# A change to a kernel

A Trainium2 kernel in raw Bass for eight cores. Each change is traced through the code before it is run; then its result is given, and at the end why.

## The inputs

From the reference program:

~~~python
kernel_name = 'mk_recurrent_d1_jaxref_1024_3e0338'
def setup_inputs(seed: int = 0):
    np.random.seed(seed)
    _w = jnp.asarray
    def _L0_attn_setup():
        import jax, jax.numpy as jnp
        import numpy as np
        B, S, D = (8, 2048, 1024)
        key = jax.random.key(seed)
        k1, k2, k3, k4 = jax.random.split(key, 4)
        return {'hidden_states': jax.random.normal(k1, (B, S, D), dtype=jnp.float32), 'w_dec_attn': jax.random.normal(k2, (D, D), dtype=jnp.float32), 'w_out': jax.random.normal(k3, (D, 2 * D), dtype=jnp.float32) * 0.02, 'b_out': jnp.zeros((D,), dtype=jnp.float32)}
    _L0_attn_in = _L0_attn_setup()
    def _L0_ffn_setup():
        import jax, jax.numpy as jnp
        import numpy as np
        HIDDEN = 1024
        INTER = 4096
        N_EXPERTS = 8
        TOP_K = 2
        INIT_STD = 0.02
        key = jax.random.key(seed)
        ks = jax.random.split(key, 6)
        x = jax.random.normal(ks[0], (2, 1024, HIDDEN), dtype=jnp.float32)
        Wg = jax.random.normal(ks[1], (N_EXPERTS, HIDDEN), dtype=jnp.float32) * INIT_STD
        W1 = jax.random.normal(ks[2], (N_EXPERTS, HIDDEN, INTER), dtype=jnp.float32) * INIT_STD
        b1 = jnp.zeros((N_EXPERTS, INTER), dtype=jnp.float32)
        W2 = jax.random.normal(ks[3], (N_EXPERTS, INTER, HIDDEN), dtype=jnp.float32) * INIT_STD
        b2 = jnp.zeros((N_EXPERTS, HIDDEN), dtype=jnp.float32)
        return {'x': x, 'Wg': Wg, 'W1': W1, 'b1': b1, 'W2': W2, 'b2': b2}
    _L0_ffn_in = _L0_ffn_setup()
    _d = {
        "L0_attn_hidden_states": _L0_attn_in["hidden_states"],
        "L0_attn_w_dec_attn": _L0_attn_in["w_dec_attn"],
        "L0_attn_w_out": _L0_attn_in["w_out"],
        "L0_attn_b_out": _L0_attn_in["b_out"],
        "L0_ffn_Wg": _L0_ffn_in["Wg"],
        "L0_ffn_W1": _L0_ffn_in["W1"],
        "L0_ffn_b1": _L0_ffn_in["b1"],
        "L0_ffn_W2": _L0_ffn_in["W2"],
        "L0_ffn_b2": _L0_ffn_in["b2"],
    }
    _x0 = _d["L0_attn_hidden_states"]
    _d["L0_attn_hidden_states"] = jax.random.normal(jax.random.fold_in(jax.random.key(seed), 1), (2, 8192, 1024), dtype=_x0.dtype)
    del _x0
    return _d
~~~

## The kernel

This version passes the check below. Parts that the changes do not touch are left out, as marked.

~~~python
from contextlib import ExitStack
import numpy as np
import ml_dtypes
import concourse.bass as bass
import concourse.mybir as mybir
from concourse.bass_utils import run_bass_kernel_spmd
F32 = mybir.dt.float32
BF16 = mybir.dt.bfloat16
I32 = mybir.dt.int32
U8 = mybir.dt.uint8
AF = mybir.ActivationFunctionType
ALU = mybir.AluOpType
AX = mybir.AxisListType
D = 1024
NE = 8
S = 8192
TQ = 2048
NQT = 16
NEG = -3.0e38
KB = 1024
NB = 24
WID = [128 if b % 3 == 1 else 256 for b in range(NB)]
TILE0 = [sum(WID[:b]) // 128 for b in range(NB + 1)]
NTILE = TILE0[NB]
NSLOT = NTILE * 128
NPC = 32
NWROW = NE * 16 * 128
UNITS = [(c2, qt) for c2 in range(8) for qt in range(2 * c2, NQT)]
NU = len(UNITS)
PAIR_U0 = [min(u for u in range(NU) if UNITS[u][0] == c) for c in range(8)] + [NU]
def n_chunks(u):
    c2, qt = UNITS[u]
    return 1 if qt == 2 * c2 else 2
# ... lines 34 to 52 stand in the diff
    d_w1, d_w2 = din("W1r", [NWROW + 128, 2048]), din("W2r", [NWROW + 128, 2048])
    d_b1, d_b2 = din("b1T", [128, 256]), din("b2", [NE, D])
    d_idb = din("ident_bf", [128, 128], BF16)
    d_cb = din("cnst_bf", [128, 256], BF16)
# ... lines 57 to 64 stand in the diff
            return e(nc.semaphore(name))
        rA = e(nc.sbuf_tensor("rA", [128, 32 * KB], U8))
        rB = e(nc.sbuf_tensor("rB", [128, 32 * KB], U8))
        rC = e(nc.sbuf_tensor("rC", [128, 64 * KB], U8))
        rD = e(nc.sbuf_tensor("rD", [128, 64 * KB], U8))
        idb = e(nc.sbuf_tensor("idb", [128, 128], BF16))
        cb = e(nc.sbuf_tensor("cb", [128, 256], BF16))
        cf = e(nc.sbuf_tensor("cf", [128, 64], F32))
# ... lines 73 to 79 left out
        pbuf = e(nc.sbuf_tensor("pbuf", [128, 2 * 1024], BF16))
# ... lines 81 to 84 left out
        widx = e(nc.sbuf_tensor("widx", [128, NB * 16], I32))
# ... lines 86 to 91 stand in the diff
        q_fm = part(rB, 0, 32 * KB, BF16)
        ctx = part(rC, 0, 64 * KB, F32)
# ... lines 94 to 136 stand in the diff
        psK = e(nc.psum_tensor("psK", [128, 1024], BF16))
# ... lines 138 to 151 stand in the diff
        t_s, t_p, t_pv = sem("t_s"), sem("t_p"), sem("t_pv")
# ... lines 153 to 160 stand in the diff
        a_e, a_p, a_h, a_ta, a_si = sem("a_e"), sem("a_p"), sem("a_h"), sem("a_ta"), sem("a_si")
        block = e(nc.Block())
        @block.sync
        def _(sp):
# ... lines 165 to 223 stand in the diff
                    sp.dma_start(out=d_ctx[qt * 128:(qt + 1) * 128, :], in_=cnb[:, :]).then_inc(o_ctx, 16)
            def load_f(qt):
                sl = qt % 4
                sp.dma_start(out=f_xT[sl], in_=d_xT[:, qt * 1024:(qt + 1) * 1024]).then_inc(l_f[sl], 16)
                sp.dma_start(out=f_ctx[sl], in_=d_ctx[qt * 128:(qt + 1) * 128, :]).then_inc(l_f[sl], 16)
            def load_fx(qt):
                sp.dma_start(out=f_x[qt % 4], in_=d_xq[qt * 128:(qt + 1) * 128, :]).then_inc(l_fx[qt % 4], 16)
            for b in range(NB):
                if b + 2 < NB:
                    load_xg(b + 2)
# ... lines 234 to 241 stand in the diff
                        load_fx(qt)
                for n in range(TILE0[b], TILE0[b + 1]):
                    sp.wait_ge(v_o, n + 1)
                    sp.dma_start(out=d_os[n * 128:(n + 1) * 128, :], in_=ost[n % 4]).then_inc(o_os[n % 4], 16)
            for qt in range(NQT):
# ... lines 247 to 253 left out
                sp.wait_ge(v_out, qt + 1)
                sp.dma_start(out=d_y[qt * 128:(qt + 1) * 128, :], in_=f_x[sl]).then_inc(o_y[sl], 16)
            for sl in range(4):
                sp.wait_ge(o_y[sl], 16 * 4)
        @block.gpsimd
        def _(g):
            last_slot, last_w = g.to_reg(NSLOT - 1), g.to_reg(NWROW - 1)
# ... lines 261 to 267 stand in the diff
                for sl in (slot1, slot2):
                    g.indirect_dma_start(
                        out=d_xs, out_offset=bass.IndirectOffsetOnAxis(ap=sl[:, tt:tt + 1], axis=0),
                        in_=xn_tm[:, tt * 1024:(tt + 1) * 1024], in_offset=None,
                        bounds_check=last_slot).then_inc(o_sc, 16)
# ... lines 273 to 279 stand in the diff
                    out=ring[k], out_offset=None, in_=d_w1 if k < 16 else d_w2,
                    in_offset=bass.IndirectOffsetOnAxis(ap=widx[:, j:j + 1], axis=0),
                    bounds_check=last_w, oob_is_err=False).then_inc(l_w[k], 16)
# ... lines 283 to 298 stand in the diff
                        fetch(b + 1, k)
                    if b:
                        g.wait_ge(t_w, (b - 1) * 16 + k + 1)
# ... lines 302 to 311 stand in the diff
            for qt in range(NQT):
# ... lines 313 to 319 left out
        @block.tensor
# ... lines 321 to 342 stand in the diff
                    t.wait_ge(v_xT, 4 * ts + 4)
# ... lines 344 to 353 left out
                elif n < 16:
                    if n == 12:
                        t.wait_ge(l_wg, 16)
                    for qt in range(4 * (n - 12), 4 * (n - 12) + 4):
                        t.wait_ge(v_xT, qt + 1)
                        for fc in range(8):
                            x = t.matmul(psX[:, qt * 8:(qt + 1) * 8],
# ... lines 361 to 394 stand in the diff
                t.wait_ge(a_e, u + 1)
# ... lines 396 to 401 left out
            def pv(u):
                c2, qt = UNITS[u]
                nk = 4 * n_chunks(u)
                t.wait_ge(a_p, u + 1)
# ... lines 406 to 417 stand in the diff
            scores(0, 0)
# ... lines 419 to 433 left out
            def first(b, ich):
# ... lines 435 to 440 left out
                if m >= 2:
# ... lines 442 to 447 stand in the diff
                                 xg[b % 2][:, fc * wid:(fc + 1) * wid], start=(fc == 0), stop=(fc == 7))
                x.then_inc(t_h, 1)
            def second(b, ich):
# ... lines 451 to 453 left out
                t.wait_ge(a_h, b * 32 + ich + 1)
# ... lines 455 to 468 left out
                if ich % 2 == 1:
                    x.then_inc(t_w, 1)
            for ich in range(32):
# ... lines 472 to 477 stand in the diff
                        second(b, i - 2)
            def turn_c(qt):
                sl = qt % 2
                t.wait_ge(l_f[qt % 4], 32 * (qt // 4 + 1))
# ... lines 482 to 488 stand in the diff
                x.then_inc(t_cT, 1)
# ... lines 490 to 496 stand in the diff
                if qt >= 2:
# ... lines 498 to 521 left out
        def _(v):
            steps = [0]
            def step(inst):
                inst.then_inc(v_step, 1)
                steps[0] += 1
                v.wait_ge(v_step, steps[0])
            def stat(i):
                so = (i % 4) * 16
                sl, turn = xs_at(i)
                v.wait_ge(l_x[sl], 16 * turn)
                if i >= 4:
                    v.wait_ge(a_xn, i - 3)
                step(v.bn_stats(stats[:, so:so + 6], xst[xs_at(i)[0]][:, 0:512]))
                step(v.bn_stats(stats[:, so + 6:so + 12], xst[xs_at(i)[0]][:, 512:1024]))
                step(v.bn_aggr(stats[:, so + 12:so + 14], stats[:, so:so + 12]))
# ... lines 537 to 561 stand in the diff
                return a.rearrange("p (t e) -> p t e", e=8)
            def by_t(a):
                return a.unsqueeze(2).to_broadcast([128, 16, 8])
            L, eq, oh1, oh2, L2, pos, cnt, incl, base = (arr(k) for k in range(9))
            oh = rt[:, 256:512].rearrange("p (t e) -> p t e", e=8)
            col = rt[:, 1280:1536]
            m1, r1, m2, r2, d12, ex = (col[:, k * 16:(k + 1) * 16] for k in range(6))
            slots, n_t, n_p, odd = col[:, 96:128], col[:, 128:136], col[:, 136:144], col[:, 144:152]
            over, over_to, ebf2 = col[:, 152:160], col[:, 184:192], col[:, 160:184]
            wide = rt[:, 1536:1920]
            last, over2, free, nth = wide[:, 0:8], wide[:, 8:16], wide[:, 16:56], wide[:, 56:96]
# ... lines 573 to 582 stand in the diff
            step(v.tensor_copy(L, psX[:, 0:128]))
# ... lines 584 to 590 left out
            step(v.scalar_tensor_tensor(L2, oh1, -1.0e30, L, ALU.mult, ALU.add))
# ... lines 592 to 604 stand in the diff
            step(v.tensor_tensor_scan(incl, rst, cnt, 0.0, ALU.mult, ALU.add))
            step(v.tensor_tensor(base, incl, cnt, ALU.subtract))
# ... lines 607 to 612 stand in the diff
                return a.unsqueeze(2).to_broadcast([128, n, m])
            def cols_of(a, n, m):
                return a.unsqueeze(1).to_broadcast([128, n, m])
# ... lines 616 to 658 left out
            step(v.tensor_tensor(tmp, place, tile, ALU.subtract))
# ... lines 660 to 692 stand in the diff
                sc = psS[:, (u % 2) * 1024:(u % 2) * 1024 + 512 * n_chunks(u)]
                v.wait_ge(t_s, u + 1)
# ... lines 695 to 701 left out
                else:
                    v.scalar_tensor_tensor(nm[:, k:k + 1], mx, -1.0, nm[:, k - 1:k], ALU.mult, ALU.min).then_inc(v_nm, 1)
            def rescale(u):
                c2, qt = UNITS[u]
                k = qt * 8 + c2
# ... lines 707 to 716 stand in the diff
                if is_last(u):
# ... lines 718 to 725 left out
                    v.tensor_scalar_mul(cnb[:, :], c_t, lsum[:, 8:9]).then_inc(v_cn, 1)
            v.wait_ge(l_k, 4 * 16)
            softmax(0)
            for u in range(NU):
                new = key_tiles(u - 1) if u else []
                for i in new[0:1]:
# ... lines 732 to 737 stand in the diff
                    stat(i)
# ... lines 739 to 741 left out
            def b1_of(b):
# ... lines 743 to 748 left out
                v.reduce_sum(b1s[:, (b % 3) * 32:(b % 3 + 1) * 32], b1tmp.rearrange("p (i e) -> p i e", e=8),
                             axis=AX.X).then_inc(v_b1, 1)
# ... lines 751 to 755 left out
            for b in range(NB):
                if b + 2 < NB:
                    b1_of(b + 2)
                for k in range(WID[b] // 128):
# ... lines 760 to 762 left out
                    else:
# ... lines 764 to 777 stand in the diff
                sl, sf = qt % 2, qt % 4
# ... lines 779 to 794 left out
        def _(s):
            steps = [0]
            def step(inst):
                inst.then_inc(a_step, 1)
                steps[0] += 1
                s.wait_ge(a_step, steps[0])
            def norm(i):
                so = (i % 4) * 16
                var, neg, nb = stats[:, so + 13:so + 14], stats[:, so + 12:so + 13], stats[:, so + 14:so + 15]
                s.wait_ge(v_var, i + 1)
                step(s.activation(var, var, AF.Ln, bias=eps))
                step(s.activation(var, var, AF.Exp, scale=-0.5))
                step(s.activation(nb, neg, AF.Identity, scale=var))
# ... lines 808 to 834 stand in the diff
# ... lines 835 to 849 left out
            for u in range(NU):
# ... lines 851 to 853 left out
                for i in key_tiles(u):
                    norm(i)
# ... lines 856 to 862 stand in the diff
                    s.wait_ge(t_w, (b - 1) * 16)
                for ich in range(32):
                    s.wait_ge(t_h, b * 32 + ich + 1)
                    s.activation(h_sb[b % 2][:, ich * WID[b]:(ich + 1) * WID[b]], HB[ich % 2][:, 0:WID[b]], AF.Gelu,
                                 bias=b1s[:, (b % 3) * 32 + ich:(b % 3) * 32 + ich + 1]).then_inc(a_h, 1)
            s.wait_ge(t_w, NB * 16)
# ... lines 869 to 877 left out
def _host_inputs(inputs):
    def arr(name):
        return np.ascontiguousarray(np.asarray(inputs[name]), dtype=np.float32)
# ... lines 881 to 886 left out
    cf = np.zeros((128, 496), dtype=np.float32)
# ... lines 888 to 918 left out
# ... lines 919 to 929 stand in the diff
# ... lines 930 to 942 left out
~~~

## The check

Each version is built for the chip and then run in the instruction-level simulator with its race detector on. The run must end, and the outputs must be finite and agree with the reference within bounds. A version can fail by a data race, a semaphore race, a deadlock, NaN or inf, wrong values, a read of memory that it has not written, or a refusal by the build. The simulator fills memory that was never written with NaN and refuses most reads of bytes that still belong to an earlier tile.

## Change 1, to the kernel above

~~~diff
--- before.py
+++ after.py
@@ -34,19 +34,31 @@
 def is_last(u):
     c2, qt = UNITS[u]
     return qt // 2 == c2
+def _plan():
+    order, unit = [(c, j) for c in range(2) for j in (1, 2, 3)], [-1] * 6
+    of7 = [(c, j) for c in (14, 15) for j in (1, 2, 3)]
+    for p in range(7):
+        u0, n = PAIR_U0[p], 16 - 2 * p
+        if p < 6:
+            order += [(c, j) for c in (2 * p + 2, 2 * p + 3) for j in (1, 2, 3)]
+            unit += [u0 + i * (n - 2) // 6 for i in range(6)]
+        if p >= 4:
+            order += of7[2 * (p - 4):2 * (p - 4) + 2]
+            unit += [u0 + (n - 2 if p < 6 else 0) + i for i in range(2)]
+    return order, unit
+ORDER, BEGIN = _plan()
+NFIRST = NQT + 6
+NXT = NQT + len(ORDER)
+READY = [NQT + 1 + max(i for i, (c, _) in enumerate(ORDER) if c // 2 == p) for p in range(8)]
 def key_tiles(u):
-    c2, qt = UNITS[u]
-    if c2 == 7:
-        return []
-    nun = 16 - 2 * c2
-    return [16 + (c2 + 1) * 8 + i for i in range(8) if i * (nun - 2) // 8 == u - PAIR_U0[c2]]
+    return [NQT + i for i, at in enumerate(BEGIN) if at == u]
 def build_nc():
     nc = bass.Bass("TRN2", target_bir_lowering=False)
     def din(name, shape, dt=F32):
         return nc.dram_tensor(name, shape, dt, kind="ExternalInput").ap()
     def scratch(name, shape, dt=BF16):
         return nc.dram_tensor(name, shape, dt, kind="Internal").ap()
-    d_xq, d_xk = din("xq", [TQ, D]), din("xk", [S, D])
+    d_xq, d_xk = din("xq", [TQ, D]), din("xk", [S - TQ, D])
     d_mask = din("masks", [2, 128, 512], BF16)
     d_wdec, d_wout = din("w_dec", [8, 128, D]), din("w_out", [16, 128, D])
     d_bout, d_wg = din("b_out", [1, D]), din("WgT", [128, 64])
@@ -57,8 +69,8 @@
     d_cf = din("cnst_f", [128, 496])
     d_y = nc.dram_tensor("y", [TQ, D], F32, kind="ExternalOutput").ap()
     d_xs, d_os = scratch("x_sorted", [NSLOT, D]), scratch("o_sorted", [NSLOT, D])
-    d_xT, d_ctx = scratch("xT_own", [128, NQT * D]), scratch("ctx_own", [TQ, D])
-    d_gT = scratch("gates_T", [NE, TQ])
+    d_xT, d_xn = scratch("xT_own", [128, NQT * D]), scratch("xn_own", [128, NQT * D])
+    d_ctx = scratch("ctx_own", [TQ, D])
     with ExitStack() as stack:
         e = stack.enter_context
         def sem(name):
@@ -86,6 +98,7 @@
         zero = cnb
         gw = e(nc.sbuf_tensor("gw", [128, 32], F32))
         b1s = e(nc.sbuf_tensor("b1s", [128, 96], F32))
+        gate_b = e(nc.sbuf_tensor("gate_b", [128, 128], BF16))
         def part(r, lo, size, dt):
             return r[:, lo:lo + size].bitcast(dt)
         xT = part(rA, 0, 32 * KB, BF16)
@@ -94,43 +107,47 @@
         wdec = part(rC, 16 * KB, 16 * KB, BF16)
         xn_tm = part(rC, 32 * KB, 32 * KB, BF16)
         h_sb = [part(rC, 0, 16 * KB, BF16), part(rB, 0, 16 * KB, BF16)]
-        wout = [part(rC, i * 2 * KB, 2 * KB, BF16) for i in range(8)]
-        wout += [part(rB, (16 + i * 2) * KB, 2 * KB, BF16) for i in range(8)]
-        xg = [part(rA, 12 * KB, 4 * KB, BF16), part(rC, 16 * KB, 4 * KB, BF16)]
+        wout = [part(rB, (16 + i * 2) * KB, 2 * KB, BF16) for i in range(8)]
+        wout += [part(rC, i * 2 * KB, 2 * KB, BF16) for i in range(8)]
+        xg = [part(rA, 12 * KB, 4 * KB, BF16), part(rC, 44 * KB, 4 * KB, BF16)]
         ost = [part(rC, 20 * KB + i * 2 * KB, 2 * KB, BF16) for i in range(4)]
-        kfm = [part(rD, i * 16 * KB, 8 * KB, BF16) for i in range(4)]
-        ktm = [part(rD, i * 16 * KB + 8 * KB, 8 * KB, BF16) for i in range(4)]
-        rt = part(rD, 32 * KB, 8 * KB, F32)
-        gT_st = part(rD, 56 * KB, 4 * KB, BF16)
-        xst = [part(rD, 40 * KB + i * 4 * KB, 4 * KB, F32) for i in range(4)]
+        c_at = [(rD, c % 4 * 16 * KB) for c in range(14)] + [(rC, 0), (rC, 16 * KB)]
+        kfm = [part(r, lo, 8 * KB, BF16) for r, lo in c_at]
+        ktm = [part(r, lo + 8 * KB, 8 * KB, BF16) for r, lo in c_at]
+        xst = [part(rD, (32 + i * 4) * KB, 4 * KB, F32) for i in range(4)]
+        xst += [part(rC, i * 4 * KB, 4 * KB, F32) for i in range(4)]
         xst += [part(rA, i * 4 * KB, 4 * KB, F32) for i in range(3)]
         ring = [part(rA, (16 + i * 4) * KB, 4 * KB, BF16) for i in range(4)]
-        ring += [part(rC, (28 + i * 4) * KB, 4 * KB, BF16) for i in range(5)]
-        ring += [part(rD, i * 4 * KB, 4 * KB, BF16) for i in range(16)]
+        ring += [part(rC, (32 + i * 4) * KB, 4 * KB, BF16) for i in range(3)]
+        ring += [part(rD, (32 + i * 4) * KB, 4 * KB, BF16) for i in range(8)]
+        ring += [part(rD, i * 4 * KB, 4 * KB, BF16) for i in range(8)]
+        ring += [part(rA, i * 4 * KB, 4 * KB, BF16) for i in range(3)]
+        ring += [part(rC, 16 * KB, 4 * KB, BF16), part(rC, 28 * KB, 4 * KB, BF16)]
         ring += [part(rC, (48 + i * 4) * KB, 4 * KB, BF16) for i in range(4)]
-        ring += [part(rA, i * 4 * KB, 4 * KB, BF16) for i in range(3)]
         b1all = masks[:, 0:512].bitcast(F32)
         b1tmp = pbuf[:, 512:1024].bitcast(F32)
-        f_x = [part(rD, i * 4 * KB, 4 * KB, F32) for i in range(4)]
-        f_xT = [part(rD, (16 + i * 2) * KB, 2 * KB, BF16) for i in range(4)]
-        f_ctx = [part(rA, (16 + i * 2) * KB, 2 * KB, BF16) for i in range(4)]
-        f_cT = [part(rA, (24 + i * 2) * KB, 2 * KB, BF16) for i in range(2)]
-        f_gT = part(rA, 28 * KB, 4 * KB, BF16)
-        f_y = [part(rC, (28 + i * 4) * KB, 4 * KB, F32) for i in range(2)]
-        f_th = [part(rC, (36 + i * 2) * KB, 2 * KB, BF16) for i in range(2)]
-        f_sg = [part(rC, (40 + i * 2) * KB, 2 * KB, BF16) for i in range(2)]
-        f_b2, f_bo = part(rC, 44 * KB, 2 * KB, BF16), part(rC, 46 * KB, 2 * KB, BF16)
-        f_o1 = [part(rD, (28 + i * 2) * KB, 2 * KB, BF16) for i in range(4)]
-        f_o2 = [part(rD, (36 + i * 2) * KB, 2 * KB, BF16) for i in range(4)]
+        f_x = [part(rD, (32 + i * 4) * KB, 4 * KB, F32) for i in range(4)]
+        f_xT = [part(rD, (48 + i * 2) * KB, 2 * KB, BF16) for i in range(4)]
+        f_ctx = [part(rD, (56 + i * 2) * KB, 2 * KB, BF16) for i in range(4)]
+        f_cT = [part(rA, (16 + i * 2) * KB, 2 * KB, BF16) for i in range(2)]
+        f_gT = part(rA, 20 * KB, 4 * KB, BF16)
+        f_b2, f_bo = part(rA, 24 * KB, 2 * KB, BF16), part(rA, 26 * KB, 2 * KB, BF16)
+        f_th = [part(rC, (32 + i * 2) * KB, 2 * KB, BF16) for i in range(2)]
+        f_sg = [part(rC, (36 + i * 2) * KB, 2 * KB, BF16) for i in range(2)]
+        f_y = [part(rC, (40 + i * 4) * KB, 4 * KB, F32) for i in range(2)]
+        f_o1 = [part(rD, (4 + i * 2) * KB, 2 * KB, BF16) for i in range(4)]
+        f_o2 = [part(rD, (12 + i * 2) * KB, 2 * KB, BF16) for i in range(4)]
         tri, ones = cb[:, 0:128], cb[:, 128:256]
         eps, mp1 = cf[:, 0:1], cf[:, 2:4]
         pidx, iota8, ebf = cf[:, 8:24], cf[:, 24:32], cf[:, 40:64]
-        cf_r = part(rD, 60 * KB, 432 * 4, F32)
+        rt = part(rD, 48 * KB, 8 * KB, F32)
+        cf_r = part(rD, 56 * KB, 432 * 4, F32)
+        big = part(rD, 60 * KB, 4 * KB, F32)
         rst, tie, thr1, thr2 = cf_r[:, 0:128], cf_r[:, 128:256], cf_r[:, 256:272], cf_r[:, 272:280]
         pairs_of, place40, count24 = cf_r[:, 280:312], cf_r[:, 312:352], cf_r[:, 352:376]
         own24, first8 = cf_r[:, 376:400], cf_r[:, 400:408]
         def xs_at(i):
-            return (i % 4, i // 4 + 1) if i < 24 else (4 + (i - 24) % 3, (i - 24) // 3 + 1)
+            return (i % 8, i // 8 + 1) if i < NFIRST else (8 + (i - NFIRST) % 3, (i - NFIRST) // 3 + 1)
         psS = e(nc.psum_tensor("psS", [128, 2048], F32))
         psX = e(nc.psum_tensor("psX", [128, 1024], F32))
         psT = e(nc.psum_tensor("psT", [128, 1024], BF16))
@@ -138,14 +155,16 @@
         TK = [psT, psK]
         HB = [psT[:, :].bitcast(F32), psK[:, :].bitcast(F32)]
         psO = [psS[:, 0:1024], psS[:, 1024:2048], psX[:, :]]
-        l_c, l_k, l_wg, l_wdec = sem("l_c"), sem("l_k"), sem("l_wg"), sem("l_wdec")
-        l_x = [sem(f"l_x{i}") for i in range(7)]
+        l_c, l_k, l_wg = sem("l_c"), sem("l_k"), sem("l_wg")
+        l_wdec = [sem("l_wdec0"), sem("l_wdec1")]
+        l_x = [sem(f"l_x{i}") for i in range(11)]
+        l_own = [sem("l_own0"), sem("l_own1")]
         l_w = [sem(f"l_w{i}") for i in range(NPC)]
         l_xg, l_b1 = [sem("l_xg0"), sem("l_xg1")], sem("l_b1")
-        l_wo, l_fc, l_gT = sem("l_wo"), sem("l_fc"), sem("l_gT")
+        l_wo, l_fc = sem("l_wo"), sem("l_fc")
         l_f = [sem(f"l_f{i}") for i in range(4)]
         l_fx, l_o = [sem(f"l_fx{i}") for i in range(4)], [sem(f"l_o{i}") for i in range(4)]
-        o_fill, o_sc, o_sp, o_gT, o_ctx = (sem(n) for n in ("o_fill", "o_sc", "o_sp", "o_gT", "o_ctx"))
+        o_fill, o_sc, o_xT, o_xn, o_ctx = (sem(n) for n in ("o_fill", "o_sc", "o_xT", "o_xn", "o_ctx"))
         o_os = [sem(f"o_os{i}") for i in range(4)]
         o_y = [sem(f"o_y{i}") for i in range(4)]
         t_xT, t_q, t_lg, t_rt, t_gT = (sem(n) for n in ("t_xT", "t_q", "t_lg", "t_rt", "t_gT"))
@@ -153,8 +172,8 @@
         t_h, t_w, t_o = sem("t_h"), sem("t_w"), sem("t_o")
         t_cT, t_out, t_yb = sem("t_cT"), sem("t_out"), sem("t_yb")
         v_step, v_zero, v_var, v_xT = sem("v_step"), sem("v_zero"), sem("v_var"), sem("v_xT")
-        v_mask, v_gd, v_gate, v_cnt, v_gT, v_slot, v_widx = (
-            sem(n) for n in ("v_mask", "v_gd", "v_gate", "v_cnt", "v_gT", "v_slot", "v_widx"))
+        v_mask, v_gd, v_cnt, v_gT, v_slot, v_widx = (
+            sem(n) for n in ("v_mask", "v_gd", "v_cnt", "v_gT", "v_slot", "v_widx"))
         v_nm, v_cx, v_cn, v_b1 = sem("v_nm"), sem("v_cx"), sem("v_cn"), sem("v_b1")
         v_o, v_cT, v_y, v_out = sem("v_o"), sem("v_cT"), sem("v_y"), sem("v_out")
         a_step, a_xn, a_q, a_ge = sem("a_step"), sem("a_xn"), sem("a_q"), sem("a_ge")
@@ -165,59 +184,76 @@
             def load_x(i):
                 sl, turn = xs_at(i)
                 if turn > 1:
-                    sp.wait_ge(a_xn, i - 3 if i < 24 else i - 2)
-                src = d_xq[i * 128:(i + 1) * 128, :] if i < 16 else d_xk[(i - 16) * 128:(i - 15) * 128, :]
+                    sp.wait_ge(a_xn, i - 7 if i < NFIRST else i - 2)
+                src = d_xq[i * 128:(i + 1) * 128, :] if i < 16 else d_xk[(3 * ORDER[i - 16][0] + ORDER[i - 16][1] - 1) * 128:
+                                                                         (3 * ORDER[i - 16][0] + ORDER[i - 16][1]) * 128, :]
                 sp.dma_start(out=xst[sl], in_=src).then_inc(l_x[sl], 16)
             load_x(0)
             sp.dma_start(out=cf[:, :], in_=d_cf[:, 0:64]).then_inc(l_c, 16)
             sp.dma_start(out=idb[:, :], in_=d_idb).then_inc(l_c, 16)
             for i in range(1, 4):
                 load_x(i)
-            for i in range(4, 8):
+            sp.wait_ge(l_wdec[0], 4 * 16)
+            for i in range(4, 16):
                 load_x(i)
             sp.dma_start(out=cb[:, :], in_=d_cb).then_inc(l_k, 16)
             for i in range(2):
                 sp.dma_start(out=masks[:, i * 512:(i + 1) * 512], in_=d_mask[i]).then_inc(l_k, 16)
             sp.dma_start(out=cf_r, in_=d_cf[:, 64:496]).then_inc(l_k, 16)
-            for i in range(8, 16):
+            for i in range(16, NFIRST):
                 load_x(i)
-            sp.wait_ge(v_zero, 1)
-            nr = NSLOT // 128
-            xs3 = d_xs.rearrange("(p r) d -> p r d", p=128)
-            for i in range(6):
-                lo, hi = nr * i // 6, nr * (i + 1) // 6
-                sp.dma_start(out=xs3[:, lo:hi, :],
-                             in_=zero[:, :].unsqueeze(1).to_broadcast([128, hi - lo, 1024])).then_inc(o_fill, 16)
-            for i in range(16, 22):
+            sp.wait_ge(v_xT, 2)
+            for c in range(2):
+                sp.dma_start(out=ktm[c][:, 0:1024], in_=xn_tm[:, c * 1024:(c + 1) * 1024]).then_inc(l_own[0], 16)
+                sp.dma_start(out=kfm[c][:, 0:1024], in_=xT[:, c * 1024:(c + 1) * 1024]).then_inc(l_own[0], 16)
+            sp.wait_ge(v_xT, 8)
+            sp.dma_start(out=d_xT[:, 0:8192], in_=xT[:, 0:8192]).then_inc(o_xT, 16)
+            sp.wait_ge(t_q, 16)
+            sp.wait_ge(t_lg, 8)
+            sp.wait_ge(o_xT, 16)
+            sp.wait_ge(l_own[0], 64)
+            for i in key_tiles(0) + key_tiles(1):
                 load_x(i)
-            load_x(22)
-            load_x(23)
+            sp.wait_ge(a_xn, 16)
+            sp.dma_start(out=d_xn, in_=xn_tm).then_inc(o_xn, 16)
             sp.wait_ge(v_xT, 16)
-            sp.dma_start(out=d_xT, in_=xT).then_inc(o_sp, 16)
-            sp.wait_ge(v_gT, 1)
-            sp.dma_start(out=d_gT, in_=gT_st[0:8, :]).then_inc(o_gT, 16)
-            sp.wait_ge(t_q, 32)
-            sp.wait_ge(t_lg, 16)
-            sp.wait_ge(o_sp, 16)
+            sp.dma_start(out=d_xT[:, 8192:16384], in_=xT[:, 8192:16384]).then_inc(o_xT, 16)
+            def load_own(p):
+                for c in (2 * p, 2 * p + 1):
+                    sp.dma_start(out=ktm[c][:, 0:1024], in_=d_xn[:, c * 1024:(c + 1) * 1024]).then_inc(l_own[p % 2], 16)
+                    sp.dma_start(out=kfm[c][:, 0:1024], in_=d_xT[:, c * 1024:(c + 1) * 1024]).then_inc(l_own[p % 2], 16)
             def load_xg(b):
                 if b >= 2:
                     sp.wait_ge(t_h, 32 * (b - 1))
                 sp.dma_start_transpose(out=xg[b % 2][:, 0:8 * WID[b]].rearrange("p (c n) -> p c n", c=8),
                                        in_=d_xs[TILE0[b] * 128:TILE0[b + 1] * 128, :]).then_inc(l_xg[b % 2], 16)
             for u in range(NU):
-                if u == 0:
-                    for i in key_tiles(0) + key_tiles(1):
-                        load_x(i)
-                if u == 16:
-                    sp.wait_ge(o_sc, 32 * 16)
-                    load_xg(0)
-                    sp.dma_start(out=b1all, in_=d_b1).then_inc(l_b1, 16)
-                if u == PAIR_U0[3] + 2:
-                    sp.wait_ge(v_cn, 5)
-                    load_xg(1)
                 if u + 2 < NU:
                     for i in key_tiles(u + 2):
                         load_x(i)
+                if u == 4:
+                    sp.wait_ge(a_xn, NFIRST)
+                    sp.wait_ge(v_widx, 1)
+                    sp.wait_ge(o_xn, 16)
+                    sp.wait_ge(o_xT, 2 * 16)
+                    load_own(1)
+                for p in range(2, 7):
+                    if u == PAIR_U0[p - 1] + 1:
+                        sp.wait_ge(t_pv, PAIR_U0[p - 1])
+                        load_own(p)
+                if u == PAIR_U0[5] + 2:
+                    sp.wait_ge(v_cn, 8)
+                    sp.wait_ge(l_own[1], 3 * 64)
+                    load_own(7)
+                if u == 16:
+                    sp.wait_ge(o_sc, 32 * 16)
+                    sp.wait_ge(t_q, 32)
+                    sp.wait_ge(t_lg, 16)
+                    load_xg(0)
+                    sp.dma_start(out=b1all, in_=d_b1).then_inc(l_b1, 16)
+                if u == PAIR_U0[5] + 3:
+                    sp.wait_ge(v_cn, 12)
+                    load_xg(1)
                 if is_last(u):
                     qt = UNITS[u][1]
                     sp.wait_ge(v_cn, qt + 1)
@@ -234,8 +270,6 @@
                 if b == NB - 1:
                     sp.wait_ge(t_h, NB * 32)
                     sp.wait_ge(o_ctx, NQT * 16)
-                    sp.wait_ge(o_gT, 16)
-                    sp.dma_start(out=f_gT[0:8, :], in_=d_gT).then_inc(l_gT, 16)
                     for qt in range(4):
                         load_f(qt)
                     for qt in range(4):
@@ -261,7 +295,15 @@
             g.dma_start(out=wgT[:, :], in_=d_wg).then_inc(l_wg, 16)
             g.wait_ge(l_x[1], 16)
             for fc in range(8):
-                g.dma_start(out=wdec[:, fc * 1024:(fc + 1) * 1024], in_=d_wdec[fc]).then_inc(l_wdec, 16)
+                g.dma_start(out=wdec[:, fc * 1024:(fc + 1) * 1024], in_=d_wdec[fc]).then_inc(l_wdec[fc // 4], 16)
+            g.wait_ge(l_x[xs_at(NFIRST - 1)[0]], 16 * xs_at(NFIRST - 1)[1])
+            g.wait_ge(v_zero, 1)
+            nr = NSLOT // 128
+            xs3 = d_xs.rearrange("(p r) d -> p r d", p=128)
+            for i in range(6):
+                lo, hi = nr * i // 6, nr * (i + 1) // 6
+                g.dma_start(out=xs3[:, lo:hi, :],
+                            in_=zero[:, :].unsqueeze(1).to_broadcast([128, hi - lo, 1024])).then_inc(o_fill, 16)
             g.wait_ge(v_slot, 2)
             g.wait_ge(o_fill, 6 * 16)
             for tt in range(NQT):
@@ -273,7 +315,7 @@
             g.wait_ge(v_widx, 1)
             g.wait_ge(t_q, 32)
             g.wait_ge(t_lg, 16)
-            g.wait_ge(o_sp, 16)
+            g.wait_ge(o_xT, 2 * 16)
             def fetch(b, k):
                 j = b * 16 + k % 16
                 g.indirect_dma_start(
@@ -283,16 +325,22 @@
             for k in range(NPC):
                 if k == 4:
                     g.wait_ge(v_cn, 12)
-                elif k == 9:
+                elif k == 7:
+                    g.wait_ge(t_pv, PAIR_U0[6])
+                elif k == 15:
                     g.wait_ge(t_pv, PAIR_U0[7])
-                elif k == 17:
+                elif k == 23:
+                    g.wait_ge(a_xn, NXT)
+                elif k == 26:
                     g.wait_ge(t_pv, NU)
-                elif k == 25:
+                elif k == 28:
                     g.wait_ge(v_cn, NQT)
-                elif k == 29:
-                    g.wait_ge(a_xn, 80)
                 fetch(0, k)
             for b in range(NB):
+                if b == 2:
+                    g.wait_ge(t_s, NU)
+                    for fc in range(8):
+                        g.dma_start(out=wout[fc], in_=d_wout[fc]).then_inc(l_wo, 16)
                 for k in range(16):
                     if b + 1 < NB:
                         g.wait_ge(t_h, b * 32 + 2 * k + 2)
@@ -302,10 +350,10 @@
                         fetch(b, 16 + k)
             g.wait_ge(t_h, NB * 32)
             g.wait_ge(t_w, (NB - 1) * 16)
-            for fc in range(16):
-                g.dma_start(out=wout[fc], in_=d_wout[fc]).then_inc(l_wo, 16)
             g.dma_start(out=f_b2[0:8, :], in_=d_b2).then_inc(l_fc, 16)
             g.dma_start(out=f_bo[0:1, :], in_=d_bout).then_inc(l_fc, 16)
+            for fc in range(8, 16):
+                g.dma_start(out=wout[fc], in_=d_wout[fc]).then_inc(l_wo, 16)
             g.wait_ge(t_w, NB * 16)
             for i in range(4):
                 g.wait_ge(o_os[i], 16 * (NTILE // 4))
@@ -321,22 +369,26 @@
         def _(t):
             def turn(i):
                 t.wait_ge(a_xn, i + 1)
-                if 2 <= i < 24:
-                    t.wait_ge(v_xT, i - 1)
+                if i < NFIRST:
+                    bank = TK[i % 2]
+                    if i >= 2:
+                        t.wait_ge(v_xT, i - 1)
+                else:
+                    bank = psK
+                    t.wait_ge(v_xT, i)
                 if i < 16:
                     src = xn_tm[:, i * 1024:(i + 1) * 1024]
                 else:
-                    src = ktm[(i - 16) // 4 % 4][:, (i % 4) * 1024:(i % 4 + 1) * 1024]
-                bank = TK[i % 2] if i < 24 else psK
-                if i >= 24:
-                    t.wait_ge(v_xT, i)
+                    c, j = ORDER[i - 16]
+                    src = ktm[c][:, j * 1024:(j + 1) * 1024]
                 for fc in range(8):
                     x = t.transpose(bank[:, fc * 128:(fc + 1) * 128], src[:, fc * 128:(fc + 1) * 128], idb[:, :])
                 x.then_inc(t_xT, 1)
             t.wait_ge(l_c, 2 * 16)
             for i in range(4):
                 turn(i)
-            t.wait_ge(l_wdec, 8 * 16)
+            for half in range(2):
+                t.wait_ge(l_wdec[half], 4 * 16)
             for n in range(32):
                 ts, fcp = divmod(n, 8)
                 if fcp == 0:
@@ -361,34 +413,30 @@
                                          xT[:, qt * 1024 + fc * 128: qt * 1024 + (fc + 1) * 128],
                                          wgT[:, fc * 8:(fc + 1) * 8], start=(fc == 0), stop=(fc == 7))
                         x.then_inc(t_lg, 1)
-                elif n == 18:
+                elif n == 20:
                     t.wait_ge(l_k, 4 * 16)
                     t.wait_ge(v_mask, 1)
                     mask = rt[:, 1920:1984].bitcast(BF16)
                     t.matmul(psX[:, 0:128], tri, mask, start=True, stop=True)
                     t.matmul(psX[:, 512:640], ones, mask, start=True, stop=True).then_inc(t_rt, 1)
-                elif n == 23:
-                    t.wait_ge(v_gate, 1)
-                    t.wait_ge(v_cnt, 1)
-                    for qt in range(NQT):
-                        x = t.transpose(psX[0:8, :].bitcast(BF16)[:, qt * 128:(qt + 1) * 128],
-                                        rt[:, 1984:2048].bitcast(BF16)[:, qt * 8:(qt + 1) * 8], idb[:, :])
-                    x.then_inc(t_gT, 1)
-                if n >= 24:
-                    turn(16 + n - 24)
+                if 14 <= n < 18:
+                    turn(16 + n - 14)
+                elif 23 <= n < 25:
+                    turn(20 + n - 23)
             def scores(u, c):
                 c2, qt = UNITS[u]
                 if c >= n_chunks(u):
                     return
                 if c == 0:
-                    t.wait_ge(v_xT, 16 + 8 * (c2 + 1))
+                    t.wait_ge(v_xT, READY[c2])
+                    t.wait_ge(l_own[c2 % 2], 64 * (c2 // 2 + 1))
                     if u >= 2:
                         t.wait_ge(a_e, u - 1)
+                keys = kfm[2 * c2 + c].rearrange("p (t c n) -> p t c n", t=4, c=8)
                 for fc in range(8):
                     x = t.matmul(psS[:, (u % 2) * 1024 + c * 512:(u % 2) * 1024 + (c + 1) * 512],
                                  q_fm[:, fc * 2048 + qt * 128: fc * 2048 + (qt + 1) * 128],
-                                 kfm[(2 * c2 + c) % 4][:, fc * 512:(fc + 1) * 512],
-                                 start=(fc == 0), stop=(fc == 7))
+                                 keys[:, :, fc, :], start=(fc == 0), stop=(fc == 7))
                 if c == n_chunks(u) - 1:
                     x.then_inc(t_s, 1)
             def turn_p(u):
@@ -406,12 +454,12 @@
                 if u:
                     t.wait_ge(v_cx, u)
                 else:
-                    t.wait_ge(v_gT, 1)
+                    t.wait_ge(v_cnt, 1)
                 for k in range(nk):
                     for dh in range(2):
                         x = t.matmul(psX[:, dh * 512:(dh + 1) * 512], ptb[:, k * 128:(k + 1) * 128],
-                                     ktm[(2 * c2 + k // 4) % 4][:, (k % 4) * 1024 + dh * 512:
-                                                                (k % 4) * 1024 + (dh + 1) * 512],
+                                     ktm[2 * c2 + k // 4][:, (k % 4) * 1024 + dh * 512:
+                                                          (k % 4) * 1024 + (dh + 1) * 512],
                                      start=(k == 0), stop=(k == nk - 1))
                 x.then_inc(t_pv, 1)
             t.wait_ge(a_q, 32)
@@ -442,6 +490,7 @@
                     t.wait_ge(a_h, m - 1)
                 elif m == 0:
                     t.wait_ge(a_p, NU)
+                    t.wait_ge(v_xT, NXT)
                 for fc in range(8):
                     x = t.matmul(HB[ich % 2][:, 0:wid],
                                  ring[k][:, fc * 256 + (ich % 2) * 128: fc * 256 + (ich % 2 + 1) * 128],
@@ -472,6 +521,13 @@
                 first(0, ich)
             for b in range(NB):
                 for i in range(34):
+                    if b == NB - 1 and i == 4:
+                        t.wait_ge(a_h, NB * 32)
+                        for qt in range(NQT):
+                            x = t.transpose(TK[qt // 8][0:8, qt % 8 * 128:(qt % 8 + 1) * 128],
+                                            gate_b[:, qt * 8:(qt + 1) * 8], idb[:, :])
+                            if qt % 8 == 7:
+                                x.then_inc(t_gT, 1)
                     if b + 1 < NB and i < 32:
                         first(b + 1, i)
                     if i >= 2:
@@ -482,7 +538,7 @@
                 if qt >= 2:
                     t.wait_ge(v_cT, qt - 1)
                 else:
-                    t.wait_ge(a_h, NB * 32)
+                    t.wait_ge(v_gT, qt + 1)
                 for fc in range(8):
                     x = t.transpose(TK[sl][:, fc * 128:(fc + 1) * 128], f_ctx[qt % 4][:, fc * 128:(fc + 1) * 128],
                                     idb[:, :])
@@ -490,7 +546,6 @@
             turn_c(0)
             t.wait_ge(l_wo, 16 * 16)
             t.wait_ge(l_fc, 2 * 16)
-            t.wait_ge(l_gT, 16)
             t.wait_ge(v_o, NTILE)
             for qt in range(NQT):
                 sl = qt % 2
@@ -537,25 +592,19 @@
                 v.tensor_tensor(stats[:, so + 12:so + 14], stats[:, so + 12:so + 14], mp1, ALU.mult).then_inc(v_var, 1)
             def evac(i):
                 v.wait_ge(t_xT, i + 1)
-                if i < 24:
-                    bank = TK[i % 2]
-                else:
-                    bank = psK
+                bank = TK[i % 2] if i < NFIRST else psK
                 if i < 16:
                     v.tensor_copy(xT[:, i * 1024:(i + 1) * 1024], bank[:, :]).then_inc(v_xT, 1)
                 else:
-                    dst = kfm[(i - 16) // 4 % 4].rearrange("p (c n) -> p c n", c=8)
-                    v.tensor_copy(dst[:, :, (i % 4) * 128:(i % 4 + 1) * 128],
-                                  bank[:, :].rearrange("p (c n) -> p c n", c=8)).then_inc(v_xT, 1)
+                    c, j = ORDER[i - 16]
+                    v.tensor_copy(kfm[c][:, j * 1024:(j + 1) * 1024], bank[:, :]).then_inc(v_xT, 1)
             v.memset(zero[:, :], 0.0).then_inc(v_zero, 1)
             step(v.memset(alpha[:, :], 0.0))
             v.wait_ge(l_c, 2 * 16)
-            for i in range(NQT):
+            for i in range(NFIRST):
                 stat(i)
-                if i >= 2:
+                if 2 <= i < 20:
                     evac(i - 2)
-            evac(NQT - 2)
-            evac(NQT - 1)
             def arr(k):
                 return rt[:, k * 128:(k + 1) * 128]
             def te(a):
@@ -573,10 +622,8 @@
             where, b_nth, b_over = wide[:, 96:120], wide[:, 120:144], wide[:, 144:168]
             rank, t_last, t_over, t_own = (wide[:, 192 + k * 32:224 + k * 32] for k in range(4))
             tile, place = wide[:, 320:352], wide[:, 352:384]
-            big = pbuf[:, :].bitcast(F32)
             tmp, tmp2 = big[:, 960:992], big[:, 992:1024]
             mask_b = rt[:, 1920:1984].bitcast(BF16)
-            gate_b = rt[:, 1984:2048].bitcast(BF16)
             g1, g2 = gw[:, 0:16], gw[:, 16:32]
             v.wait_ge(t_lg, 16)
             v.wait_ge(l_k, 4 * 16)
@@ -592,13 +639,15 @@
             choose(L2, m2, r2, oh2)
             v.tensor_tensor(mask_b, oh1, oh2, ALU.add).then_inc(v_mask, 1)
             v.tensor_tensor(d12, m2, m1, ALU.subtract).then_inc(v_gd, 1)
+            evac(18)
+            evac(19)
             v.wait_ge(a_ge, 1)
             step(v.tensor_scalar_add(d12, ex, 1.0))
             step(v.reciprocal(g1, d12))
             step(v.tensor_tensor(g2, ex, g1, ALU.mult))
             step(v.tensor_tensor(te(eq), te(oh1), by_t(g1), ALU.mult))
             step(v.tensor_tensor(te(L2), te(oh2), by_t(g2), ALU.mult))
-            v.tensor_tensor(gate_b, eq, L2, ALU.add).then_inc(v_gate, 1)
+            step(v.tensor_tensor(gate_b[:, :], eq, L2, ALU.add))
             v.wait_ge(t_rt, 1)
             et = "p (e t) -> p e t"
             step(v.tensor_copy(cnt.rearrange(et, t=16), psX[:, 512:640].rearrange("p (t e) -> p e t", e=8)))
@@ -607,6 +656,8 @@
             v.tensor_tensor(te(pos), base.rearrange("p (e t) -> p t e", t=16), te(psX[:, 0:128]),
                             ALU.add).then_inc(v_cnt, 1)
             v.wait_ge(v_cnt, 1)
+            evac(20)
+            evac(21)
             def grid(n, m):
                 return big[:, 0:n * m].rearrange("p (n m) -> p n m", m=m)
             def rows_of(a, n, m):
@@ -660,33 +711,26 @@
             step(v.scalar_tensor_tensor(slots, tmp, 128.0, rank, ALU.mult, ALU.add))
             v.tensor_copy(slot1[:, :], slots[:, 0:16]).then_inc(v_slot, 1)
             v.tensor_copy(slot2[:, :], slots[:, 16:32]).then_inc(v_slot, 1)
-            b3, n4 = b_nth.rearrange("p (e k) -> p e k", k=3), nth[:, 0:32].rearrange("p (e k) -> p e k", k=4)
-            step(v.tensor_copy(b3[:, :, 0:1], n4[:, :, 0:1]))
-            step(v.tensor_copy(b3[:, :, 1:2], nth[:, 32:40].unsqueeze(2)))
-            step(v.tensor_copy(b3[:, :, 2:3], n4[:, :, 2:3]))
-            step(v.tensor_tensor(grid(24, 8), rows_of(b_nth, 24, 8), cols_of(over_to, 24, 8), ALU.is_gt))
-            step(v.reduce_sum(b_over, grid(24, 8), axis=AX.X))
-            step(v.tensor_scalar(tmp[:, 0:24], b_over, 8.0, None, ALU.is_lt))
-            step(v.scalar_tensor_tensor(tmp[:, 0:24], b_nth, 0.0, tmp[:, 0:24], ALU.is_gt, ALU.mult))
-            step(v.tensor_tensor(b_over, b_over, own24, ALU.subtract))
-            step(v.tensor_tensor(b_over, b_over, tmp[:, 0:24], ALU.mult))
-            step(v.tensor_tensor(ebf, own24, b_over, ALU.add))
-            same = col[:, 224:224 + NB - 1]
-            step(v.tensor_tensor(same, ebf[:, 1:NB], ebf[:, 0:NB - 1], ALU.is_equal))
-            step(v.tensor_copy(ebf2, ebf))
-            step(v.scalar_tensor_tensor(ebf2[:, 1:NB], same, 8.0, ebf[:, 1:NB], ALU.mult, ALU.add))
-            w5 = wide[:, 0:16 * NB].rearrange("p (b j) -> p b j", j=16)
-            step(v.scalar_tensor_tensor(w5, ebf2.unsqueeze(2).to_broadcast([128, NB, 16]), 2048.0,
-                                        pidx.unsqueeze(1).to_broadcast([128, NB, 16]), ALU.mult, ALU.add))
-            v.tensor_scalar_min(widx[:, :], wide[:, 0:16 * NB], cf[:, 4:5]).then_inc(v_widx, 1)
-            v.wait_ge(t_gT, 1)
-            v.tensor_copy(gT_st[0:8, :], psX[0:8, :].bitcast(BF16)).then_inc(v_gT, 1)
-            for i in range(16, 24):
-                stat(i)
-                if i >= 18:
-                    evac(i - 2)
-            evac(22)
-            evac(23)
+            def tables():
+                b3, n4 = b_nth.rearrange("p (e k) -> p e k", k=3), nth[:, 0:32].rearrange("p (e k) -> p e k", k=4)
+                step(v.tensor_copy(b3[:, :, 0:1], n4[:, :, 0:1]))
+                step(v.tensor_copy(b3[:, :, 1:2], nth[:, 32:40].unsqueeze(2)))
+                step(v.tensor_copy(b3[:, :, 2:3], n4[:, :, 2:3]))
+                step(v.tensor_tensor(grid(24, 8), rows_of(b_nth, 24, 8), cols_of(over_to, 24, 8), ALU.is_gt))
+                step(v.reduce_sum(b_over, grid(24, 8), axis=AX.X))
+                step(v.tensor_scalar(tmp[:, 0:24], b_over, 8.0, None, ALU.is_lt))
+                step(v.scalar_tensor_tensor(tmp[:, 0:24], b_nth, 0.0, tmp[:, 0:24], ALU.is_gt, ALU.mult))
+                step(v.tensor_tensor(b_over, b_over, own24, ALU.subtract))
+                step(v.tensor_tensor(b_over, b_over, tmp[:, 0:24], ALU.mult))
+                step(v.tensor_tensor(ebf, own24, b_over, ALU.add))
+                same = col[:, 224:224 + NB - 1]
+                step(v.tensor_tensor(same, ebf[:, 1:NB], ebf[:, 0:NB - 1], ALU.is_equal))
+                step(v.tensor_copy(ebf2, ebf))
+                step(v.scalar_tensor_tensor(ebf2[:, 1:NB], same, 8.0, ebf[:, 1:NB], ALU.mult, ALU.add))
+                w5 = wide[:, 0:16 * NB].rearrange("p (b j) -> p b j", j=16)
+                step(v.scalar_tensor_tensor(w5, ebf2.unsqueeze(2).to_broadcast([128, NB, 16]), 2048.0,
+                                            pidx.unsqueeze(1).to_broadcast([128, NB, 16]), ALU.mult, ALU.add))
+                v.tensor_scalar_min(widx[:, :], wide[:, 0:16 * NB], cf[:, 4:5]).then_inc(v_widx, 1)
             def softmax(u):
                 c2, qt = UNITS[u]
                 k = qt * 8 + c2
@@ -707,10 +751,14 @@
                 c_t = ctx[:, qt * 1024:(qt + 1) * 1024]
                 v.wait_ge(t_pv, u + 1)
                 if c2 == 0:
-                    if qt == 4:
+                    if qt == 0:
+                        v.wait_ge(a_xn, NFIRST)
+                    elif qt == 4:
                         v.wait_ge(t_q, 32)
                     elif qt == 8:
                         v.wait_ge(o_sc, 32 * 16)
+                        v.wait_ge(o_xn, 16)
+                        v.wait_ge(l_own[0], 64)
                     v.tensor_copy(c_t, psX[:, :]).then_inc(v_cx, 1)
                 else:
                     v.scalar_tensor_tensor(c_t, c_t, alpha[:, k:k + 1], psX[:, :], ALU.mult, ALU.add).then_inc(v_cx, 1)
@@ -732,6 +780,8 @@
                     evac(i)
                 if u + 1 < NU:
                     softmax(u + 1)
+                if u == 0:
+                    tables()
                 for i in new[1:2]:
                     evac(i)
                 for i in key_tiles(u):
@@ -764,14 +814,16 @@
                         v.wait_ge(t_w, (b + 1) * 16)
                     if n >= 4:
                         v.wait_ge(o_os[n % 4], 16 * (n // 4))
+                    if b == NB - 1 and k == 0:
+                        for half in range(2):
+                            v.wait_ge(t_gT, half + 1)
+                            v.tensor_copy(f_gT[0:8, half * 1024:(half + 1) * 1024], TK[half][0:8, :]).then_inc(v_gT, 1)
                     v.tensor_copy(ost[n % 4], psO[n % 3]).then_inc(v_o, 1)
             def evac_c(qt):
                 sl = qt % 2
                 v.wait_ge(t_cT, qt + 1)
                 if qt >= 2:
                     v.wait_ge(t_out, qt - 1)
-                else:
-                    v.wait_ge(t_w, NB * 16)
                 v.tensor_copy(f_cT[sl], TK[sl][:, :]).then_inc(v_cT, 1)
             evac_c(0)
             for qt in range(NQT):
@@ -808,27 +860,28 @@
                 if i < 16:
                     dst = xn_tm[:, i * 1024:(i + 1) * 1024]
                 else:
-                    dst = ktm[(i - 16) // 4 % 4][:, (i % 4) * 1024:(i % 4 + 1) * 1024]
-                    if i == 28:
-                        s.wait_ge(o_gT, 16)
-                    if i >= 48:
-                        s.wait_ge(t_pv, PAIR_U0[(i - 16) // 8 - 1])
+                    c, j = ORDER[i - 16]
+                    dst = ktm[c][:, j * 1024:(j + 1) * 1024]
+                    if c == 3:
+                        s.wait_ge(v_widx, 1)
+                    elif 4 <= c < 14:
+                        s.wait_ge(t_pv, PAIR_U0[c // 2 - 1])
+                    elif c >= 14:
+                        s.wait_ge(v_cn, 8)
                 s.activation(dst, xst[xs_at(i)[0]], AF.Identity, scale=var, bias=nb).then_inc(a_xn, 1)
             s.wait_ge(l_c, 2 * 16)
-            for i in range(6):
+            for i in range(5):
                 norm(i)
             for n in range(32):
                 ts, fcp = divmod(n, 8)
-                if n < 10:
-                    norm(6 + n)
+                if n < 17:
+                    norm(5 + n)
                 s.wait_ge(t_q, n + 1)
                 s.copy(q_fm[:, fcp * 2048 + ts * 512: fcp * 2048 + (ts + 1) * 512],
                        psS[:, (n % 4) * 512:(n % 4 + 1) * 512]).then_inc(a_q, 1)
-                if n == 17:
+                if n == 19:
                     s.wait_ge(v_gd, 1)
                     s.activation(rt[:, 1360:1376], rt[:, 1344:1360], AF.Exp).then_inc(a_ge, 1)
-                if 22 <= n < 30:
-                    norm(16 + n - 22)
             def softmax(u):
                 c2, qt = UNITS[u]
                 k = qt * 8 + c2
@@ -856,7 +909,7 @@
             for b in range(NB):
                 s.wait_ge(v_b1, b + 1)
                 if b == 0:
-                    s.wait_ge(v_cn, NQT)
+                    s.wait_ge(t_pv, NU)
                 elif b == 1:
                     s.wait_ge(t_s, NU)
                 else:
@@ -919,11 +972,13 @@
     i, j = np.arange(128)[:, None], np.arange(512)[None, :]
     for core in range(8):
         s, m = core // 4, core % 4
-        allow = np.broadcast_to(j < m * 128 + i, (2, 128, 512)).copy()
+        tiles = [m] + [n for n in range(4) if n != m]
+        pos = np.array(tiles)[j // 128] * 128 + j % 128
+        allow = np.broadcast_to(pos < m * 128 + i, (2, 128, 512)).copy()
         if m == 0:
             allow[0, 0, 0] = True
         im = dict(shared)
-        im["xk"] = np.ascontiguousarray(x[s])
+        im["xk"] = np.ascontiguousarray(x[s].reshape(16, 4, 128, D)[:, tiles[1:]]).reshape(S - TQ, D)
         im["xq"] = np.ascontiguousarray(x[s].reshape(16, 4, 128, D)[:, m]).reshape(TQ, D)
         im["masks"] = np.where(allow, np.float32(0.0), np.float32(NEG)).astype(ml_dtypes.bfloat16)
         in_maps.append(im)
~~~

### Trace

1. Inventory, in diff order.
- `_plan`, `ORDER`, `BEGIN`, `READY`, `NFIRST=22`, `NXT=64`, `key_tiles`: key tiles become three per chunk. `d_xk` shrinks to S-TQ rows.
- `d_gT` goes; `d_xn` and `gate_b` arrive.
- The rA to rD map is redrawn: `xg`, `c_at`, `xst`, `ring`, `wout`, `f_*`, `rt`, `cf_r`, `big`.
- Semaphores: `l_wdec` splits in two, `l_x` grows to 11; `l_own`, `o_xT`, `o_xn` are new; `l_gT`, `o_sp`, `o_gT`, `v_gate` go.
- SP: own tiles are copied by `l_own`/`load_own`. Pool: the zero fill moves here, with new `fetch` gates and early `wout`.
- PE: turns move, `keys[:, :, fc, :]` is the moving operand, gates are transposed in the last block.
- DVE: `tables()` moves into u == 0 and evacuations move. ACT: `norm` schedule and waits. Host: mask and `xk` reordered.

2. The plan. `PAIR_U0` = 0,16,30,42,52,60,66,70,72. `order` has 6+36+6 = 48 entries, and `unit` (starting with six -1) also has 48. Pair 0 begins at units 0,2,4,7,9,11; p=5 at 60,60,61,62,62,63, then 64,65; p=6 at 66,67. `READY` is 22 and 28 for pairs 0 and 1, 52, 60 and 64 for pairs 5, 6 and 7. Tiles of chunk 14 or 15 sit between pairs in the order, but `evac` follows that same order, so a count of `v_xT` names the right tiles. Tiles of unit 63 are evacuated in the DVE's u=64 and those of 67 in u=68, ahead of pairs 6 and 7.

3. Are key order and mask consistent? `tiles = [m] + ...` puts the core's own tile first. `xk` takes `tiles[1:]`, and `load_x` reads row block `3*c + j - 1`. Own tile c is `xq` tile c, copied to columns 0:1024. `pos` maps back to true positions, and P·V contracts in the same tile order. Values agree. `kfm` is now [t][fc][n], as `xT` is, so `keys[:, :, fc, :]` is 4×128 = 512 columns into one bank; every step is within a partition. The Trainium skill states the 512-column limit, which holds; it does not say that a three-dimensional moving operand with a flat output is refused.

4. Start-up: can it lock? ACT does norms 0..4, then `norm(5 + n)` for n<17. The tight case is ACT n=15, `norm(20)`, needing `v_var` 21. The DVE reaches stat(20) after evac(17), which needs turn(17), PE n=15. PE needs `a_xn` 18 (ACT n=12), `v_xT` 16 (evac(15), at stat(17)) and at most the q copies before ACT n=12 if banks rotate by four. None depends on norm(20). At n=17, turn(19) needs `a_xn` 20 (ACT n=14) and `v_xT` 18. Mask matmuls at n=20 need `v_mask`; ACT n=19 needs `v_gd`; both follow `t_lg` 16, finished at n=15. turn(20) at n=23 needs evac(18), which comes before the DVE waits on `a_ge`; turn(21) needs evac(19). Evacs 20 and 21 follow `v_cnt`, after `t_rt` from n=20. The chain is open.

5. Input slots. `load_x(i)` for i<22 waits `a_xn >= i-7`, so norm(i-8) has released slot i%8. The later three slots wait `i-2`, releasing tile i-3. Slots 8..10 lie on `xT` tiles 0..5; the first load follows `t_q` 16, `t_lg` 8, `o_xT` 16 and `l_own[0]` 64, covering all printed readers. `l_wdec[half]` receives exactly 4×16 each.

6. rD before pair 1. Chunk 2 covers the `xst` slots at 32..48 KB, chunk 3 covers `rt`, `cf_r` and `big`. `load_own(1)` waits `a_xn` 22, `v_widx` 1, `o_xn` and `o_xT` 32. `norm` of chunk 3 waits `v_widx`. kfm[2] is evacuated only after `a_xn` 23. Could something clobber `over_to` or `nth` between routing and `tables()`? The first rD writes above 32 KB are those just listed; tile 22 is staged in rA and its stat comes after `tables()`. Closed. `big` ends at 64 KB exactly.

7. rD reuse and `l_own`. `load_own(2)` at u=17 waits `t_pv` 16, `load_own(3)` at 31 waits 30, `load_own(6)` at 61 waits 60: each names the pair two earlier as finished. ACT waits `PAIR_U0[c // 2 - 1]`, the same rule. Scores wait 64·(c2//2+1) on alternate semaphores. The next load on a semaphore comes only after the previous pair on it was consumed; pair 7 is the exception, and it waits `l_own[1]` 192. So partial increments cannot mix. SP loads `key_tiles(u + 2)` before each such wait, so the waited-for units already have their tiles.

8. rC. `ctx` tiles 0..3 cover `xst` 4..7: `a_xn` NFIRST at qt 0. Tile 4 on `wdec`: `t_q` 32. Tile 8 on `xn_tm`: `o_sc`, `o_xn`, `l_own[0]`. Chunks 14 and 15 overwrite tiles 0..7 after `v_cn` 8. h_sb[0] overwrites chunk 14 after `t_pv` NU, and `ost` lies on chunk 15, written after PE output blocks. All ordered.

9. `ring`: 4+3+8+8+3+2+4 = 32. Pieces 4..6 (ctx 8..10) wait `v_cn` 12. Pieces 7..14 (chunks 10, 11) wait `t_pv` 66. Pieces 15..22 (chunks 12, 13) wait 70. Pieces 23..25 (rA staging) wait `a_xn` 64. Pieces 26 and 27 (chunk 15) wait NU, and 28..31 wait `v_cn` 16. xg[1] on ctx 11 waits `v_cn` 12; units 60 and 61 are its last, and SP waits at 63. The Pool queue's order of waits is met by attention alone, without expert blocks.

10. Moved PSUM uses. pv(0) overwrites psX after `v_cnt`, whose instruction is the last psX reader there; the gate transpose no longer uses psX. psK turns wait `v_xT` i, and `first` at m=0 waits `v_xT` NXT before using both half-banks.

11. Gates at the tail. `gate_b` is written by a completed `step` before `v_cnt`; PE passes `v_cnt` in pv(0). In b=23, i=4, PE waits `a_h` 768: all `first` were issued in b=22, and ACT needs `v_b1` 24 and `t_w` 352 for block 23. TK is then free of GELU readers. The DVE copies to `f_gT`, on ring[1], a W1 piece already consumed. turn_c(0) and turn_c(1) wait `v_gT` 1 and 2 before reusing each bank, so PE has both halves ordered before output tile 8 and half 0 before tile 0. PE does not need the DVE's block-23 work to reach i=4.

12. Tail buffers. `f_x`, `f_xT`, `f_ctx` lie on W1 pieces 7..14, loaded after `t_h` 768. `f_o1`, `f_o2` lie on W2 pieces 16..19, and Pool loads those after `t_w` 384. `wout` 0..7 overwrites q_fm's upper half after `t_s` NU; h_sb[1] is the lower half. `wout` 8..15 overwrites h_sb[0] after `t_w` 368, covering block 22, its last user. `f_cT`, `f_b2`, `f_bo` use consumed W1 pieces.

13. The fill moved to Pool: `cnb` is overwritten by rescale(0) in partly omitted lines. A guard on `o_fill` there cannot be seen, so nothing is concluded; the printed scatter does wait `o_fill` 96. Pool's fill needs only tile 21 and `v_zero`, so such a guard could not lock. `gate_b` adds 256 bytes per partition; the total cannot be formed.

14. No fault is found. The riskiest new access is `load_own(1)` writing over the routing tables; `sp.wait_ge(v_widx, 1)` with `sp.wait_ge(a_xn, NFIRST)` closes it. What remains is the unseen `cnb` guard and the flat-output matmul form. The forecast is a pass.

Verdict before the run: it passes the check (chance of passing: 80 in 100).

### Result

The version passed the check.

## Why change 1 passed

A near version failed with a semaphore race:

~~~text
SemaphoreRace: SP (I-52) waits for semaphore $103 l_wdec >= 64, which can be met by Pool (I-505) (incremented it to 16), Pool (I-506) (incremented it to 32), Pool (I-507) (incremented it to 48), Pool (I-508) (incremented it to 64) and also by Pool (I-509) (incremented it to 80), Pool (I-510) (incremented it to 96), Pool (I-511) (incremented it to 112), Pool (I-512) (incremented it to 128): on hardware the wait may pass after either.
~~~

From that version to this one:

~~~diff
--- before.py
+++ after.py
@@ -156,5 +156,6 @@
         HB = [psT[:, :].bitcast(F32), psK[:, :].bitcast(F32)]
         psO = [psS[:, 0:1024], psS[:, 1024:2048], psX[:, :]]
-        l_c, l_k, l_wg, l_wdec = sem("l_c"), sem("l_k"), sem("l_wg"), sem("l_wdec")
+        l_c, l_k, l_wg = sem("l_c"), sem("l_k"), sem("l_wg")
+        l_wdec = [sem("l_wdec0"), sem("l_wdec1")]
         l_x = [sem(f"l_x{i}") for i in range(11)]
         l_own = [sem("l_own0"), sem("l_own1")]
@@ -193,5 +194,5 @@
             for i in range(1, 4):
                 load_x(i)
-            sp.wait_ge(l_wdec, 4 * 16)
+            sp.wait_ge(l_wdec[0], 4 * 16)
             for i in range(4, 16):
                 load_x(i)
@@ -295,5 +296,5 @@
             g.wait_ge(l_x[1], 16)
             for fc in range(8):
-                g.dma_start(out=wdec[:, fc * 1024:(fc + 1) * 1024], in_=d_wdec[fc]).then_inc(l_wdec, 16)
+                g.dma_start(out=wdec[:, fc * 1024:(fc + 1) * 1024], in_=d_wdec[fc]).then_inc(l_wdec[fc // 4], 16)
             g.wait_ge(l_x[xs_at(NFIRST - 1)[0]], 16 * xs_at(NFIRST - 1)[1])
             g.wait_ge(v_zero, 1)
@@ -387,5 +388,6 @@
             for i in range(4):
                 turn(i)
-            t.wait_ge(l_wdec, 8 * 16)
+            for half in range(2):
+                t.wait_ge(l_wdec[half], 4 * 16)
             for n in range(32):
                 ts, fcp = divmod(n, 8)
~~~

The easiest place to break is the new SP pacing wait in front of `for i in range(4, 16)`, meant to pass when half of the eight `w_dec` pieces have landed. In the near version all eight Pool DMAs add 16 to one `l_wdec`, and SP waits for 64. The message names the pair: I-505 to I-508 should meet the wait, but I-509 to I-512 were also issued and are ordered neither after the wait nor after those four, so 64 need not mean the first four.

Here `.then_inc(l_wdec[fc // 4], 16)` gives each semaphore four increments, 64 in all. `sp.wait_ge(l_wdec[0], 4 * 16)` can then be met only by all four of pieces 0 to 3, and the two PE waits by all eight. The rule is the message's: a wait races when an increment that it did not count is ordered neither after it nor after the increments that it counted, and can help to meet it in place of one of those. The Trainium skill's DMA page says the same of DMAs sharing a semaphore: early completions of a later one fill the count.

In the near version the PE still waited for `8 * 16`, the full total, before reading `wdec`. The raced SP wait only holds back SP's own queue, from x tile 4 on; x slots 4 to 7 lie at rC 0 to 16 KB, beside `wdec` at 16 to 32 KB; wrong data from it on a chip is not shown (not run).

The trace in hindsight. The forecast was right. Step 5 decided it: "`l_wdec[half]` receives exactly 4×16 each", recounted as fc 0 to 3 and fc 4 to 7 through `fc // 4`. Step 7 does the same for `l_own`: 64 per pair, and 192 before pair 7.

One clause is wrong, without effect: step 9 calls units 60 and 61 the last of ctx 11, but unit 60 is (5, 10) and its last is unit 61 alone; the two units together bring `v_cn` to 12, so the wait it argues for holds. In step 6, `o_xn` at 16 and `o_xT` at 32 recount as written.

Steps resting on left-out lines: step 4 ("if banks rotate by four"), step 11 (the use of `f_gT` per output tile), step 12 (the Pool loads after `t_w` 384) and step 13 (the `cnb` guard). The pass settles step 13's guard and step 3's three-dimensional moving operand for the checker only; neither was run on a chip.

To carry over. When a change adds a wait for part of a batch of DMAs that share one semaphore, check that every other increment of it is ordered after the wait or after the increments that the wait counts; otherwise give that part its own semaphore.
